# Reordering of the routing-index arithmetic, the shared-expert matmuls and the gather/scatter lag around the start of the expert units

A Trainium2 kernel in raw Bass, reviewed for correctness before it was run.

## The reference

~~~python
import numpy as np
import jax
import jax.numpy as jnp
def _softmax(x, axis=-1):
    return jax.nn.softmax(x, axis=axis)
def _gelu(x):
    return jax.nn.gelu(x, approximate=True)
def _silu(x):
    return jax.nn.silu(x)
def _sigmoid(x):
    return jax.nn.sigmoid(x)
def _layernorm(x, axis=-1, eps=1e-05):
    m = jnp.mean(x, axis=axis, keepdims=True)
    v = jnp.var(x, axis=axis, keepdims=True)
    return (x - m) / jnp.sqrt(v + eps)
def _scatter_add(tgt, idx, src, axis=0):
    return tgt.at[idx].add(src)
def _segment_sum(src, seg, n):
    return jax.ops.segment_sum(src, seg, n)
kernel_name = 'mk_seq_preln_d1_jaxref_r8_dd4255'
def setup_inputs(seed: int=0):
    np.random.seed(seed)
    _w = jnp.asarray
    def _L0_attn_setup():
        import jax, jax.numpy as jnp
        import numpy as np
        import math
        B_SZ, T, D_IN, D_OUT, N = (8, 512, 128, 128, 64)
        RMIN, RMAX, MAX_PHASE = (0.9, 1.0, 6.283)
        key = jax.random.key(seed)
        ks = jax.random.split(key, 9)
        x = jax.random.normal(ks[0], (B_SZ, T, D_IN), dtype=jnp.float32)
        u1 = jax.random.uniform(ks[1], (N,), dtype=jnp.float32)
        u2 = jax.random.uniform(ks[2], (N,), dtype=jnp.float32)
        nu_log = jnp.log(-0.5 * jnp.log(u1 * (RMAX + RMIN) * (RMAX - RMIN) + RMIN ** 2))
        theta_log = jnp.log(MAX_PHASE * u2)
        lam_mod = jnp.exp(-jnp.exp(nu_log))
        gamma_log = jnp.log(jnp.sqrt(1.0 - jnp.square(lam_mod)))
        B_re = jax.random.normal(ks[3], (N, D_IN), dtype=jnp.float32) / math.sqrt(2 * D_IN)
        B_im = jax.random.normal(ks[4], (N, D_IN), dtype=jnp.float32) / math.sqrt(2 * D_IN)
        C_re = jax.random.normal(ks[5], (D_OUT, N), dtype=jnp.float32) / math.sqrt(N)
        C_im = jax.random.normal(ks[6], (D_OUT, N), dtype=jnp.float32) / math.sqrt(N)
        D = jax.random.normal(ks[7], (D_OUT, D_IN), dtype=jnp.float32) / math.sqrt(D_IN)
        return {'x': x, 'nu_log': nu_log, 'theta_log': theta_log, 'gamma_log': gamma_log, 'B_re': B_re, 'B_im': B_im, 'C_re': C_re, 'C_im': C_im, 'D': D}
    _L0_attn_in = _L0_attn_setup()
    def _L0_ffn_setup():
        import jax, jax.numpy as jnp
        import numpy as np
        B, T, C = (2, 64, 128)
        I = 512
        E = 8
        K = 2
        key = jax.random.key(seed)
        ks = jax.random.split(key, 8)
        s = 0.02
        return {'x': jax.random.normal(ks[0], (B, T, C), jnp.float32), 'Wr1': jax.random.normal(ks[1], (C, C // 4), jnp.float32) * s, 'br1': jnp.zeros((C // 4,), jnp.float32), 'Wr2': jax.random.normal(ks[2], (C // 4, E), jnp.float32) * s, 'br2': jnp.zeros((E,), jnp.float32), 'Ws1': jax.random.normal(ks[3], (C, I), jnp.float32) * s, 'bs1': jnp.zeros((I,), jnp.float32), 'Ws2': jax.random.normal(ks[4], (I, C), jnp.float32) * s, 'bs2': jnp.zeros((C,), jnp.float32), 'We1': jax.random.normal(ks[5], (E, C, I), jnp.float32) * s, 'be1': jnp.zeros((E, I), jnp.float32), 'We2': jax.random.normal(ks[6], (E, I, C), jnp.float32) * s, 'be2': jnp.zeros((E, C), jnp.float32)}
    _L0_ffn_in = _L0_ffn_setup()
    _d = {'L0_attn_x': _L0_attn_in['x'], 'L0_attn_nu_log': _L0_attn_in['nu_log'], 'L0_attn_theta_log': _L0_attn_in['theta_log'], 'L0_attn_gamma_log': _L0_attn_in['gamma_log'], 'L0_attn_B_re': _L0_attn_in['B_re'], 'L0_attn_B_im': _L0_attn_in['B_im'], 'L0_attn_C_re': _L0_attn_in['C_re'], 'L0_attn_C_im': _L0_attn_in['C_im'], 'L0_attn_D': _L0_attn_in['D'], 'L0_ffn_Wr1': _L0_ffn_in['Wr1'], 'L0_ffn_br1': _L0_ffn_in['br1'], 'L0_ffn_Wr2': _L0_ffn_in['Wr2'], 'L0_ffn_br2': _L0_ffn_in['br2'], 'L0_ffn_Ws1': _L0_ffn_in['Ws1'], 'L0_ffn_bs1': _L0_ffn_in['bs1'], 'L0_ffn_Ws2': _L0_ffn_in['Ws2'], 'L0_ffn_bs2': _L0_ffn_in['bs2'], 'L0_ffn_We1': _L0_ffn_in['We1'], 'L0_ffn_be1': _L0_ffn_in['be1'], 'L0_ffn_We2': _L0_ffn_in['We2'], 'L0_ffn_be2': _L0_ffn_in['be2']}
    _x0 = _d['L0_attn_x']
    _d['L0_attn_x'] = jax.random.normal(jax.random.fold_in(jax.random.key(seed), 1), (2, 1024, 128), dtype=_x0.dtype)
    del _x0
    return _d
def reference(L0_attn_x, L0_attn_nu_log, L0_attn_theta_log, L0_attn_gamma_log, L0_attn_B_re, L0_attn_B_im, L0_attn_C_re, L0_attn_C_im, L0_attn_D, L0_ffn_Wr1, L0_ffn_br1, L0_ffn_Wr2, L0_ffn_br2, L0_ffn_Ws1, L0_ffn_bs1, L0_ffn_Ws2, L0_ffn_bs2, L0_ffn_We1, L0_ffn_be1, L0_ffn_We2, L0_ffn_be2):
    def _L0_attn_ref(x, nu_log, theta_log, gamma_log, B_re, B_im, C_re, C_im, D):
        import jax, jax.numpy as jnp
        import numpy as np
        import math
        B_SZ, T, D_IN, D_OUT, N = (8, 512, 128, 128, 64)
        RMIN, RMAX, MAX_PHASE = (0.9, 1.0, 6.283)
        lam = jnp.exp(-jnp.exp(nu_log) + 1j * jnp.exp(theta_log))
        gamma = jnp.exp(gamma_log)
        Bmat = B_re + 1j * B_im
        Bu = jnp.einsum('bti,ni->btn', x.astype(Bmat.dtype), Bmat) * gamma
        A = jnp.broadcast_to(lam, Bu.shape)
        def combine(e1, e2):
            a1, b1 = e1
            a2, b2 = e2
            return (a1 * a2, a2 * b1 + b2)
        _, states = jax.lax.associative_scan(combine, (A, Bu), axis=1)
        Cmat = C_re + 1j * C_im
        y = jnp.einsum('btn,on->bto', states, Cmat).real + jnp.einsum('bti,oi->bto', x, D)
        return y
    def _L0_ffn_ref(x, Wr1, br1, Wr2, br2, Ws1, bs1, Ws2, bs2, We1, be1, We2, be2):
        import jax, jax.numpy as jnp
        import numpy as np
        B, T, C = (2, 64, 128)
        I = 512
        E = 8
        K = 2
        Bb, Tt, Cc = x.shape
        xf = x.reshape(-1, Cc)
        logits = jax.nn.relu(xf @ Wr1 + br1) @ Wr2 + br2
        gates = jax.nn.softmax(logits, axis=-1)
        tg, ti = jax.lax.top_k(gates, K)
        tg = jax.nn.softmax(tg / K, axis=-1)
        out = jax.nn.silu(xf @ Ws1 + bs1) @ Ws2 + bs2
        for e in range(E):
            h = jax.nn.silu(xf @ We1[e] + be1[e]) @ We2[e] + be2[e]
            w = jnp.sum(tg * (ti == e), axis=-1)
            out = out + w[:, None] * h
        return out.reshape(Bb, Tt, Cc)
    x = L0_attn_x
    x = x + _L0_attn_ref(_layernorm(x, axis=-1), L0_attn_nu_log, L0_attn_theta_log, L0_attn_gamma_log, L0_attn_B_re, L0_attn_B_im, L0_attn_C_re, L0_attn_C_im, L0_attn_D)
    x = x + _L0_ffn_ref(_layernorm(x, axis=-1), L0_ffn_Wr1, L0_ffn_br1, L0_ffn_Wr2, L0_ffn_br2, L0_ffn_Ws1, L0_ffn_bs1, L0_ffn_Ws2, L0_ffn_bs2, L0_ffn_We1, L0_ffn_be1, L0_ffn_We2, L0_ffn_be2)
    return x
_drawn_inputs = setup_inputs
def setup_inputs(seed=0):
    import zlib
    import numpy as np
    out = dict(_drawn_inputs(seed))
    spreads = {'L0_ffn_br1': (0.0, 0.666),
     'L0_ffn_br2': (0.0, 0.1),
     'L0_ffn_bs1': (0.0, 0.566),
     'L0_ffn_bs2': (0.0, 0.1),
     'L0_ffn_be1': (0.0, 0.8),
     'L0_ffn_be2': (0.0, 0.1)}
    factors = {'L0_ffn_Wr1': 3.188}
    for name, (base, spread) in spreads.items():
        noise = np.random.default_rng([zlib.crc32(name.encode()), seed]).standard_normal(out[name].shape)
        drawn = base * np.exp(spread * noise) if base else spread * noise
        out[name] = jnp.asarray(drawn.astype(out[name].dtype))
    for name, factor in factors.items():
        out[name] = (out[name] * factor).astype(out[name].dtype)
    return out
~~~

## The kernel before

This version passed the check below.

Parts that the change does not touch are left out, as marked.

~~~python
from contextlib import ExitStack
import concourse.bass as bass
from concourse import mybir
F32 = mybir.dt.float32
F32R = mybir.dt.float32r
BF16 = mybir.dt.bfloat16
I32 = mybir.dt.int32
U32 = mybir.dt.uint32
ALU = mybir.AluOpType
ACT = mybir.ActivationFunctionType
AX = mybir.AxisListType
P = 128
TILES = 16
GROUPS = 4
TG = TILES // GROUPS
GT = TG * P
SEQ_GROUPS = 2
NS = 64
C = 128
I = 512
IC = I // P
E = 8
K = 2
R = 32
TOKENS = TILES * P
BLOCKS = K * TILES
UNITS = K * TOKENS // P + E - 1
RING = 3
AHEAD = 12
LAG = 7
ROUND = 12
ROUNDS = UNITS // ROUND
FINE = 32
COARSE = GT // FINE
OW2, OB1, OB2, WCOLS = I, 2 * I, 2 * I + IC, 2 * I + IC + C
EPS = 1e-5
WARM_UP = 5
TO_INT = 12582912.0
TWO_PI_HI, TWO_PI_LO = 6.28125, 0.0019353071795864769
PI_DOWN = 3.1415925
TOP_12 = 0xFFFFF000
assert LAG <= AHEAD and ROUND % RING == 0 and ROUND % AHEAD == 0 and UNITS % RING == 0
def seq_moe_kernel(nc, x, prm, bt, ct, dt, wr1, br1, wr2, shw, bs2, exw, be2, out):
    xn_dram = nc.dram_tensor("xn_rows", [TOKENS, C], F32, kind="Internal").ap()
    y_dram = nc.dram_tensor("y_rows", [K * TOKENS + UNITS * P, C], F32, kind="Internal").ap()
    with ExitStack() as ctx:
        def sb(name, shape, dtype=F32):
            return ctx.enter_context(nc.sbuf_tensor(name, shape, dtype))
        def sem(name):
            return ctx.enter_context(nc.semaphore(name))
        ident = sb("ident", [P, P])
        before = sb("before", [P, P], BF16)
        ones = sb("ones", [P, P], BF16)
        swap = sb("swap", [P, P])
        row_iota = sb("row_iota", [P, P], BF16)
        unit_iota = sb("unit_iota", [P, UNITS + 2])
        block_iota = sb("block_iota", [P, BLOCKS])
        part_iota = sb("part_iota", [P, 1])
        step_iota = sb("step_iota", [P, TOKENS // P])
        spare_iota = sb("spare_iota", [P, UNITS])
        rank_iota = sb("rank_iota", [P, E])
        restart = sb("restart", [P, E, BLOCKS])
        euler = sb("euler", [P, 1])
        inv_euler = sb("inv_euler", [P, 1])
        neg_half = sb("neg_half", [P, TG])
        sign = sb("sign", [P, 1])
        zeros = sb("zeros", [P, GT], BF16)
        half_pi = sb("half_pi", [P, 1])
        prm_s = sb("prm_s", [P, 3])
        bt_s = sb("bt_s", [P, 2, P])
        ct_s = sb("ct_s", [P, 2, C])
        cw = sb("cw", [P, 2, C])
        dt_s = sb("dt_s", [P, C])
        wr1_s = sb("wr1_s", [P, R])
        br1_s = sb("br1_s", [R, 1])
        wr2_s = sb("wr2_s", [R + 1, E])
        shw_s = sb("shw_s", [P, OB2])
        bs2_s = sb("bs2_s", [P, C])
        w1_parts = [sb(f"w1_part{n}", [P, I], F32R) for n in range(2)]
        exw_s = sb("exw_s", [P, E * WCOLS])
        pw = sb("pw", [P, 5])
        ang = sb("ang", [P, 8])
        steps = sb("steps", [P, FINE + COARSE + 1])
        angs = sb("angs", [P, 4, FINE + COARSE + 1])
        turns = sb("turns", [P, 2, FINE + COARSE + 1])
        pause = sb("pause", [P, 1])
        quiet = sb("quiet", [P, 2])
        cos = sb("cos", [P, GT])
        sin = sb("sin", [P, GT])
        cos_t = sb("cos_t", [P, GT])
        sin_t = sb("sin_t", [P, GT])
        carry = sb("carry", [P, P])
        fine, coarse = turns[:, :, 0:FINE], turns[:, :, FINE:]
        xs = sb("xs", [P, TILES, C])
        xn = sb("xn", [P, TILES, C])
        xnt = sb("xnt", [P, TOKENS])
        x1 = sb("x1", [P, TILES, C])
        acc = xs
        xn2t = sb("xn2t", [P, TOKENS])
        bn = sb("bn", [P, 2, TILES, 6])
        mv = sb("mv", [P, 2, TILES, 2])
        veps = sb("veps", [P, 2, TILES])
        rstd = sb("rstd", [P, 2, TILES])
        xsum, nmean, xsq, shift = (sb(n, [P, TILES]) for n in ("xsum", "nmean", "xsq", "shift"))
        t1 = sb("t1", [P, GROUPS, GT])
        t2 = sb("t2", [P, GROUPS, GT])
        zs = sb("zs", [P, GROUPS, GT])
        h1 = sb("h1", [R + 1, TOKENS])
        x_parts = [sb(f"x_part{n}", [P, GROUPS - 1, GT], F32R) for n in range(2)]
        lg = sb("lg", [P, TILES, E])
        lmax = sb("lmax", [P, TILES])
        gates = sb("gates", [P, TILES, E])
        rest = sb("rest", [P, TILES, E])
        pick = sb("pick", [P, TILES, E])
        gsum = sb("gsum", [P, TILES])
# ... lines 116 to 135 left out
        from_who = spot[:, BLOCKS * UNITS:3 * BLOCKS * UNITS].rearrange("p (j n u) -> p j n u", n=2, u=UNITS)
        inv = sb("inv", [P, UNITS])
        spare = sb("spare", [P, UNITS])
        dest = sb("dest", [P, UNITS])
        dest_u = sb("dest_u", [P, UNITS], U32)
        tok_i = sb("tok_i", [P, UNITS], U32)
        tok_u = sb("tok_u", [P, UNITS], U32)
        past = sb("past", [1, UNITS + 2, E])
        who = sb("who", [1, UNITS + 2])
# ... lines 145 to 152 left out
        bank = [ctx.enter_context(nc.psum_tensor(f"bank{i}", [P, GT], F32)) for i in range(8)]
        HB = bank[0:3]
        HU = [(bank[0], bank[7]), (bank[1], bank[6]), (bank[2], bank[5])]
        TB, YB = bank[3], bank[4]
        YF = (bank[5], bank[7])
        RH = (bank[6], bank[3])
        RB = bank[6]
        LB = bank[7]
        SB = (bank[5], YB, bank[6], bank[5])
# ... lines 162 to 169 left out
        acc_made, h1_done, h1_made, lg_done, xn_stored = (sem(n) for n in ("acc_made", "h1_done", "h1_made", "lg_done", "xn_stored"))
        dve, lmaxed, exped, wdiff, routed, prefixed, posed, who_made, rows_made, inv_done, idx_made = (
            sem(n) for n in ("dve", "lmaxed", "exped", "wdiff", "routed", "prefixed", "posed", "who_made", "rows_made", "inv_done", "idx_made"))
        blocks_made, parts_made = sem("blocks_made"), sem("parts_made")
        high_made, low_made = sem("high_made"), sem("low_made")
# ... lines 175 to 183 left out
        CONSTS = 22
        HALVES = (slice(0, BLOCKS // 2), slice(BLOCKS // 2, BLOCKS))
        DVE_ROWS = BLOCKS - 5
        y_view = y_dram[0:K * TOKENS, :].rearrange("(k i p) c -> p k i c", k=K, p=P)
        x_view = x.rearrange("b (i p) c -> p (b i) c", p=P)
        out_view = out.rearrange("b (i p) c -> p (b i) c", p=P)
        xn_view = xn_dram.rearrange("(i p) c -> p i c", p=P)
        def tiles(g):
            return slice(TG * g, TG * g + TG)
        def toks(g):
            return slice(GT * g, GT * g + GT)
# ... lines 195 to 229 left out
        def _(pool):
# ... lines 231 to 262 left out
            def start_acc(g):
# ... lines 264 to 266 left out
                pool.tensor_tensor(acc[:, tiles(g), :], x1[:, tiles(g), :],
                                   bs2_s[:, None, :].broadcast_to([P, TG, C]), ALU.add).then_inc(acc_made, 1)
            rstd_of(0, 0, rstd1, stats1)
            rstd_from_sums(1)
# ... lines 271 to 290 left out
            for t, n, step, base, cm in (
                (row_iota, P, 1, 0, 0), (unit_iota, UNITS + 2, 1, 0, 0), (block_iota, BLOCKS, 1, 1, 0),
                (part_iota, 1, 1, 0, 1), (step_iota, TOKENS // P, P, 0, 0),
                (spare_iota, UNITS, P, K * TOKENS + P, 1), (rank_iota, E, -1, E, 0),
            ):
                pool.iota(t[:], [[step, n]], base=base, channel_multiplier=cm,
# ... lines 297 to 320 left out
            for j in range(DVE_ROWS, BLOCKS):
                pool.tensor_scalar(in_row[:, j, :], row_iota[:], pr[:, j:j + 1], None, ALU.is_equal).then_inc(posed_by_pool, 1)
            def gather(u):
                b = u % AHEAD
                if u == 0:
                    pool.wait_ge(idx_made, 1)
                    pool.wait_ge(xn_stored, 16 * GROUPS)
                if u >= AHEAD:
                    pool.wait_ge(turned_x, u - AHEAD + 1)
                pool.indirect_dma_start(xg[:, b, :], None, xn_dram,
                                        bass.IndirectOffsetOnAxis(tok_u[:, u:u + 1], 0)).then_inc(gathered[b], 16)
            def scatter(u):
                b = u % RING
                if u == 0:
                    pool.wait_ge(idx_made, 2)
                pool.wait_ge(ys_made, u + 1)
                pool.indirect_dma_start(y_dram, bass.IndirectOffsetOnAxis(dest_u[:, u:u + 1], 0),
                                        ys[:, b, :], None).then_inc(scattered[b], 16)
            for u in range(UNITS + LAG):
                if u < UNITS:
                    gather(u)
                if u >= LAG:
                    scatter(u - LAG)
            for g in range(GROUPS - 1):
                pool.wait_ge(weighted, g + 1)
# ... lines 346 to 348 left out
        def _(act):
# ... lines 350 to 369 left out
            def sums(g):
                act.wait_ge(ld_x[g], 16)
                for i in range(TG * g, TG * g + TG):
                    ins = act.activation(xn[:, i, :], xs[:, i, :], ACT.Identity, accum_out=xsum[:, i:i + 1])
                ins.then_inc(act_steps, 1)
                act.wait_ge(act_steps, 2 * g - 1)
                act.activation(nmean[:, tiles(g)], xsum[:, tiles(g)], ACT.Copy, scale=-1.0 / C).then_inc(act_steps, 1)
            def squares(g):
                act.wait_ge(act_steps, 2 * g)
                for i in range(TG * g, TG * g + TG):
                    ins = act.activation(xn[:, i, :], xs[:, i, :], ACT.Square, bias=nmean[:, i:i + 1],
                                         accum_out=xsq[:, i:i + 1])
                ins.then_inc(squared, 1)
            def normalize(g):
                act.wait_ge(rstd1, g + 1)
                for i in range(TG * g, TG * g + TG):
                    ins = act.activation(xn[:, i, :], xs[:, i, :], ACT.Identity, bias=shift[:, i:i + 1],
                                         scale=rstd[:, 0, i:i + 1])
# ... lines 388 to 447 left out
            for g in range(GROUPS):
                act.wait_ge(ld_y[0][g], 16)
                for i in range(TG * g, TG * g + TG):
                    ins = act.activation(yk[0][:, i, :], yk[0][:, i, :], ACT.Copy, scale=wk[:, 0, i:i + 1])
                ins.then_inc(weighted, 1)
        @block.vector
        def _(v):
# ... lines 455 to 459 left out
            def stats(n, g, src, signal):
                for i in range(TG * g, TG * g + TG):
                    ins = v.bn_stats(bn[:, n, i, :], src[:, i, :])
                link(ins)
                for i in range(TG * g, TG * g + TG):
                    ins = v.bn_aggr(mv[:, n, i, :], bn[:, n, i, :])
                link(ins)
                v.tensor_scalar(veps[:, n, tiles(g)], mv[:, n, tiles(g), 1], EPS, None, ALU.add).then_inc(signal, 1)
            def normalize(n, g, src, ready, signal):
                v.wait_ge(ready, g + 1)
                for i in range(TG * g, TG * g + TG):
                    ins = v.tensor_scalar(xn[:, i, :], src[:, i, :], mv[:, n, i, 0:1], rstd[:, n, i:i + 1],
                                          ALU.subtract, ALU.mult)
# ... lines 473 to 480 left out
            v.wait_ge(powed, 1)
            link(v.tensor_scalar(ang[:, 0:1].bitcast(U32), pw[:, 0:1].bitcast(U32), TOP_12, None, ALU.bitwise_and))
            v.tensor_scalar(ang[:, 2:3], pw[:, 0:1], 0.15915494309189535, None, ALU.mult)
            link(v.tensor_tensor(ang[:, 1:2], pw[:, 0:1], ang[:, 0:1], ALU.subtract))
# ... lines 485 to 521 left out
            def scan(g):
                v.wait_ge(turned, 2 * g + 2)
                link(v.tensor_tensor(t1[:, g, :], t1[:, g, :], t2[:, g, :], ALU.add))
                start = 0.0
                if g % SEQ_GROUPS:
                    v.wait_ge(carried, g // SEQ_GROUPS + 1)
                    start = HB[2][:, 0:1]
                v.tensor_tensor_scan(zs[:, g, :], pw[:, 2:3].broadcast_to([P, GT]), t1[:, g, :], start,
                                     ALU.mult, ALU.add).then_inc(scanned, 1)
                v.wait_ge(scanned, g + 1)
                v.tensor_tensor(t1[:, g, :], cos[:], zs[:, g, :], ALU.mult).then_inc(u1_made, 1)
            def residual(g):
                v.wait_ge(y_done, g + 1)
                v.tensor_tensor(x1[:, tiles(g), :], xs[:, tiles(g), :],
                                YF[g % 2][:].rearrange("p (i c) -> p i c", c=C), ALU.add).then_inc(x1_made, 1)
                v.wait_ge(x1_made, g + 1)
                stats(1, g, x1, stats2)
            for g in range(GROUPS + 1):
                if g < GROUPS:
                    turn(g)
                    scan(g)
                    if g == 0:
                        make_carry()
                if 2 <= g < GROUPS:
                    normalize(1, g - 2, x1, rstd2, xn2_made)
                if 1 <= g <= GROUPS:
                    residual(g - 1)
            for g in (2, 3):
                normalize(1, g, x1, rstd2, xn2_made)
            v.wait_ge(ld_sh, 32)
            v.tensor_copy(w1_parts[0][:], shw_s[:, 0:I]).then_inc(high_made, 1)
            for g in range(1, GROUPS):
                v.wait_ge(xn2t_made, g + 1)
                v.tensor_copy(x_parts[0][:, g - 1, :], xn2t[:, toks(g)]).then_inc(high_made, 1)
            wide = [P, TILES, E]
            v.wait_ge(lg_done, GROUPS)
            lgp = LB[:, 0:TILES * E].rearrange("p (i e) -> p i e", e=E)
            link(v.tensor_reduce(lmax[:], lgp, AX.X, ALU.max))
            v.tensor_tensor(lg[:], lgp, lmax[:, :, None].broadcast_to(wide), ALU.subtract).then_inc(lmaxed, 1)
            v.wait_ge(exped, 1)
            v.wait_ge(cst, CONSTS)
            left = gates
            for k in range(K):
                link(v.tensor_reduce(top[:, k, :], left[:], AX.X, ALU.max))
                link(v.tensor_tensor(pick[:], left[:], top[:, k, :, None].broadcast_to(wide), ALU.is_equal))
                link(v.tensor_tensor(pick[:], pick[:], rank_iota[:, None, :].broadcast_to(wide), ALU.mult))
                link(v.tensor_reduce(key[:], pick[:], AX.X, ALU.max))
                ins = v.tensor_tensor(chosen[:, k, :, :], pick[:], key[:, :, None].broadcast_to(wide), ALU.is_equal)
                if k == 0:
                    link(ins)
                    link(v.scalar_tensor_tensor(rest[:], chosen[:, 0, :, :], -2.0, gates[:], ALU.mult, ALU.add))
                    left = rest
                else:
                    ins.then_inc(routed, 1)
            v.wait_ge(prefixed, 2)
            ps, tot = (RB[:, n * 256:n * 256 + 256] for n in (0, 1))
            by_block = [P, E, BLOCKS]
            link(v.tensor_tensor_scan(upto[:].rearrange("p e j -> p (e j)"), restart[:].rearrange("p e j -> p (e j)"),
                                      tot, 0.0, ALU.mult, ALU.add))
            v.tensor_tensor(posn[:], upto[:], tot.rearrange("p (e j) -> p e j", e=E), ALU.subtract)
            link(v.tensor_tensor(full[:], upto[:, :, BLOCKS - 1:BLOCKS].broadcast_to([P, E, 16]),
                                 step_iota[:, None, :].broadcast_to([P, E, 16]), ALU.is_gt))
            v.tensor_tensor(posn[:], posn[:], ps.rearrange("p (e j) -> p e j", e=E), ALU.add)
            link(v.tensor_reduce(unit_count[:, 1:], full[:], AX.X, ALU.add))
            link(v.tensor_tensor_scan(units_to[:], ones[:, 0:E + 1], unit_count[:], 0.0, ALU.mult, ALU.add))
            link(v.scalar_tensor_tensor(posn[:], units_to[:, 0:E, None].broadcast_to(by_block), float(P), posn[:],
                                        ALU.mult, ALU.add))
            link(v.tensor_tensor(posn[:], posn[:], chosen[:].rearrange("p k i e -> p e (k i)"), ALU.mult))
            link(v.tensor_reduce(pos[:], posn[:].rearrange("p e j -> p j e"), AX.X, ALU.add))
            link(v.tensor_copy(pos_i[:], pos[:]))
            v.tensor_scalar(pu_i[:], pos_i[:], 7, None, ALU.logical_shift_right)
            link(v.tensor_scalar(pr_i[:], pos_i[:], P - 1, None, ALU.bitwise_and))
            v.tensor_copy(pu[:], pu_i[:])
            link(v.tensor_copy(pr[:], pr_i[:]))
            for blocks in HALVES:
                per_unit = [P, BLOCKS // 2, UNITS]
                v.tensor_tensor(in_unit[:, blocks, :], pu[:, blocks, None].broadcast_to(per_unit),
                                unit_iota[:, None, 0:UNITS].broadcast_to(per_unit), ALU.is_equal).then_inc(rows_made, 1)
            for j in range(DVE_ROWS):
                v.tensor_scalar(in_row[:, j, :], row_iota[:], pr[:, j:j + 1], None, ALU.is_equal).then_inc(posed, 1)
            def add_shared(g):
                v.wait_ge(sh2, g + 1)
                v.wait_ge(acc_made, g + 1)
                v.tensor_tensor(acc[:, tiles(g), :], acc[:, tiles(g), :],
                                SB[g][:].rearrange("p (i c) -> p i c", c=C), ALU.add).then_inc(sh_added, 1)
            every = [1, UNITS + 2, E]
            link(v.tensor_tensor(past[:], units_to[0:1, None, 1:].broadcast_to(every),
                                 unit_iota[0:1, :, None].broadcast_to(every), ALU.is_le))
            link(v.tensor_reduce(who[:], past[:], AX.X, ALU.add))
            link(v.tensor_scalar(who[:], who[:], float(E - 1), float(WCOLS), ALU.min, ALU.mult))
            v.tensor_copy(who_i[:], who[:]).then_inc(who_made, 1)
            v.wait_ge(inv_done, 1)
            spot_of = [LB[:, P + n * UNITS:P + n * UNITS + UNITS] for n in range(2)]
            link(v.tensor_copy(inv[:], spot_of[0]))
            link(v.scalar_tensor_tensor(dest[:], spot_of[1], float(P), inv[:], ALU.mult, ALU.add))
            link(v.tensor_scalar(tok_i[:], dest[:], float(TOKENS - P), None, ALU.add))
            v.tensor_scalar(tok_u[:], tok_i[:], TOKENS - 1, None, ALU.bitwise_and).then_inc(idx_made, 1)
            link(v.scalar_tensor_tensor(spare[:], spot_of[1], 0.0, spare_iota[:], ALU.is_equal, ALU.mult))
            link(v.scalar_tensor_tensor(dest[:], dest[:], -float(P), spare[:], ALU.add, ALU.add))
            v.tensor_copy(dest_u[:], dest[:]).then_inc(idx_made, 1)
            def set_weights(off, b):
                v.tensor_copy(wring[:, b, :], exw_s[:, bass.ds(off, WCOLS)]).then_inc(w_set, 1)
            def take_x(u, b):
                v.wait_ge(turned_x, u + 1)
                v.tensor_copy(xgt[:, b, :], TB[:, 0:P]).then_inc(xgt_made, 1)
            def take_y(u, b, landed):
                v.wait_ge(s2_done, u + 1)
                if landed is not None:
                    v.wait_ge(scattered[b], landed)
                v.tensor_tensor(ys[:, b, :], YB[:, 0:C], wring[:, b, OB2:], ALU.add).then_inc(ys_made, 1)
            regs = [v.alloc_register(f"offset{n}") for n in range(ROUND + 2)]
            def offsets(u, n):
                v.load(regs[0:n], who_i[0:1, bass.ds(u, n)])
                return [v.snap(r, min_val=0, max_val=(E - 1) * WCOLS) for r in regs[0:n]]
            def unit(u, n, landed, off):
                if n + 1 < UNITS:
                    take_x(u + 1, (n + 1) % RING)
                if n:
                    take_y(u - 1, (n - 1) % RING, landed)
                if off is not None:
                    if n:
                        v.wait_ge(ys_made, u)
                    set_weights(off, (n + 2) % RING)
            def landed(n):
                return 16 * ((n - 1) // RING) if n > RING else None
            v.wait_ge(ld_ex, 32)
            v.wait_ge(who_made, 1)
            offs = offsets(0, ROUND + 2)
            set_weights(offs[0], 0)
            take_x(0, 0)
            set_weights(offs[1], 1)
            add_shared(2)
            add_shared(1)
            unit(0, 0, None, offs[2])
            add_shared(0)
            unit(1, 1, landed(1), offs[3])
            v.tensor_tensor(wtmp[:, 0, :], top[:, 1, :], top[:, 0, :], ALU.subtract)
            link(v.tensor_reduce(gsum[:], gates[:], AX.X, ALU.add))
            link(v.reciprocal(ginv[:], gsum[:]))
            v.tensor_tensor(wtmp[:, 0, :], wtmp[:, 0, :], ginv[:], ALU.mult).then_inc(wdiff, 1)
            for u in range(2, ROUND):
                unit(u, u, landed(u), offs[u + 2])
            v.wait_ge(exped, 2)
            v.tensor_scalar(wk[:, 0, :], wtmp[:, 1, :], -0.5, 0.5, ALU.mult, ALU.add)
            v.tensor_scalar(wk[:, 1, :], wtmp[:, 1, :], 0.5, 0.5, ALU.mult, ALU.add).then_inc(wk_made, 1)
            with v.Fori(1, ROUNDS) as r:
                offs = offsets(r * ROUND + 2, ROUND)
                for n in range(ROUND):
                    per_round = 16 * ROUND // RING
                    unit(r * ROUND + n, ROUND + n, r * per_round + (landed(ROUND + n) - per_round), offs[n])
            offs = offsets(ROUND * ROUNDS + 2, UNITS - ROUND * ROUNDS - 2) + [None, None]
            for u in range(ROUND * ROUNDS, UNITS):
                unit(u, u, landed(u), offs[u - ROUND * ROUNDS])
            take_y(UNITS - 1, (UNITS - 1) % RING, landed(UNITS))
            v.wait_ge(wk_made, 1)
            for g in range(GROUPS):
                if g == GROUPS - 2:
                    add_shared(GROUPS - 1)
                if g == GROUPS - 1:
                    v.wait_ge(weighted, g + 1)
                    v.wait_ge(sh_added, GROUPS)
                    link(v.tensor_tensor(acc[:, tiles(g), :], acc[:, tiles(g), :], yk[0][:, tiles(g), :], ALU.add))
                v.wait_ge(ld_y[1][g], 16)
                for i in range(TG * g, TG * g + TG):
                    ins = v.scalar_tensor_tensor(acc[:, i, :], yk[1][:, i, :], wk[:, 1, i:i + 1], acc[:, i, :],
                                                 ALU.mult, ALU.add)
                ins.then_inc(added, 1)
        @block.tensor
        def _(pe):
            def transposes(dst, src, g, ready, signal):
                pe.wait_ge(ready, g + 1)
                for i in range(TG):
                    ins = pe.transpose(dst[:, i * P:i * P + P], src[:, TG * g + i, :], ident[:])
                ins.then_inc(signal, 1)
            def first_turn(g):
                if g:
                    pe.wait_ge(xnt_made, g)
                transposes(TB, xn, g, xn1_made, t1_done)
            def second_turn(g):
                if g:
                    pe.wait_ge(xn2t_made, g)
                transposes(YB, xn, g, xn2_made, t2_done)
            def inputs(g):
                pe.wait_ge(xnt_made, g + 1)
                for n in range(2):
                    if g:
                        pe.wait_ge(turned, 2 * (g - 1) + n + 1)
                    pe.matmul(HB[n][:], bt_s[:, n, :], xnt[:, toks(g)], start=True, stop=True).then_inc(bu_done, 1)
            def y_part(g, i):
                return YF[g % 2][:, i * C:i * C + C]
            def direct(g):
                if g >= 2:
                    pe.wait_ge(x1_made, g - 1)
                if g == 0:
                    pe.wait_ge(ld_c, 32)
                for i in range(TG):
                    pe.matmul(y_part(g, i), xnt[:, GT * g + i * P:GT * g + i * P + P], dt_s[:],
                              start=(i == 0), stop=False)
            def outputs(g):
                if g == 0:
                    pe.wait_ge(tabled, 2)
                for n, (part, made) in enumerate(((t1, u1_made), (t2, u2_made))):
                    pe.wait_ge(made, g + 1)
                    for i in range(TG):
                        ins = pe.matmul(y_part(g, i), part[:, g, i * P:i * P + P], cw[:, n, :],
                                        start=False, stop=(n == 1 and i == TG - 1))
                ins.then_inc(y_done, 1)
            def router(g):
                pe.wait_ge(xn2t_made, g + 1)
                if g == 0:
                    pe.wait_ge(ld_r, 48)
                elif g == 1:
                    pe.wait_ge(xnt_made, GROUPS)
                else:
                    pe.wait_ge(h1_made, g - 1)
                pe.matmul(RH[g % 2][0:R, :], wr1_s[:], xn2t[:, toks(g)], start=True, stop=True).then_inc(h1_done, 1)
            def logits(g):
                if g == 0:
                    pe.wait_ge(zeroed, 2)
                    pe.wait_ge(x1_made, GROUPS)
                pe.wait_ge(h1_made, g + 1)
                for i in range(TG * g, TG * g + TG):
                    ins = pe.matmul(LB[:, i * E:i * E + E], h1[:, i * P:i * P + P], wr2_s[:], start=True, stop=True)
                ins.then_inc(lg_done, 1)
            def turn_over(g):
# ... lines 747 to 750 left out
            def shared_1(n):
# ... lines 752 to 770 left out
                ins.then_inc(sh1, 1)
            def shared_2(g, tiles=range(TG)):
                pe.wait_ge(sh_act, IC * (g + 1))
                if g == 0:
# ... lines 775 to 777 left out
                for i in tiles:
                    for c in range(IC):
                        ins = pe.matmul(SB[g][:, i * C:i * C + C], hs[:, g % 2, c, i * P:i * P + P],
                                        shw_s[:, OW2 + c * C:OW2 + c * C + C], start=(c == 0), stop=(c == IC - 1))
                if tiles[-1] == TG - 1:
                    ins.then_inc(sh2, 1)
            pe.wait_ge(zeroed, 1)
            with pe.Fori(0, WARM_UP):
                for _ in range(4):
                    pe.matmul(LB[:], zeros[:, 0:P], zeros[:], start=True, stop=True)
            pe.wait_ge(cst, 8)
            first_turn(0)
# ... lines 790 to 809 left out
            outputs(3)
            second_turn(1)
            shared_1(1)
            router(1)
            logits(0)
            shared_1(2)
            second_turn(2)
            logits(1)
            second_turn(3)
            router(2)
            router(3)
            logits(2)
            logits(3)
            for n in range(3, 6):
                shared_1(n)
            shared_2(0, range(2))
            pe.wait_ge(cst, CONSTS)
            pe.wait_ge(routed, 1)
            rows = chosen[:].rearrange("p k i e -> p e (k i)")
            for n, lhs in enumerate((before, ones)):
                pe.matmul(RB[:, n * 256:n * 256 + 256], lhs[:], rows, start=True, stop=True).then_inc(prefixed, 1)
            for n in (6, 7):
                shared_1(n)
            shared_2(0, range(2, TG))
            for n in (8, 9):
                shared_1(n)
            shared_2(1, range(2))
            for j in range(BLOCKS):
                if j % (BLOCKS // 2) == 0:
                    half = j // (BLOCKS // 2)
                    pe.wait_ge(parts_made, half + 1)
                    pe.wait_ge(blocks_made, half + 1)
                if j < DVE_ROWS:
                    pe.wait_ge(posed, j + 1)
                else:
                    pe.wait_ge(posed_by_pool, j + 1 - DVE_ROWS)
                ins = pe.matmul(LB[:, P:P + 2 * UNITS], in_row[:, j, :], from_who[:, j, :, :].rearrange("p n u -> p (n u)"),
                                start=(j == 0), stop=(j == BLOCKS - 1))
                if j == 7 or j == 15:
                    shared_1(10 + j // 8)
                if j == 15:
                    shared_2(1, range(2, 3))
            ins.then_inc(inv_done, 1)
            shared_2(1, range(3, TG))
            def turn_x(u, n, landed):
                pe.wait_ge(gathered[n % AHEAD], landed)
                if n:
                    pe.wait_ge(xgt_made, u)
                else:
                    pe.wait_ge(h1_made, GROUPS)
                pe.transpose(TB[:, 0:P], xg[:, n % AHEAD, :], ident[:]).then_inc(turned_x, 1)
            def up(u, n):
                b = n % RING
                if n == 0:
                    pe.wait_ge(sh_act, IC * (GROUPS - 1))
                elif n == 1:
                    pe.wait_ge(sh_added, 1)
                elif n == 2:
                    pe.wait_ge(sh_added, 3)
                pe.wait_ge(w_set, u + 1)
                pe.wait_ge(xgt_made, u + 1)
                for c in range(IC):
                    ins = pe.matmul(HU[b][c // 2][:, c % 2 * P:c % 2 * P + P], wring[:, b, c * P:c * P + P],
                                    xgt[:, b, :], start=True, stop=True)
                    if c % 2:
                        ins.then_inc(s1_done, 1)
            def down(u, n):
                b = n % RING
                if n:
                    pe.wait_ge(ys_made, u)
                else:
                    pe.wait_ge(sh_added, 2)
                for c in range(IC):
                    pe.wait_ge(h_made, u * IC + c + 1)
                    ins = pe.matmul(YB[:, 0:C], he[:, b, c, :], wring[:, b, OW2 + c * C:OW2 + c * C + C],
                                    start=(c == 0), stop=(c == IC - 1))
                ins.then_inc(s2_done, 1)
            def unit(u, n, landed):
                if n + 1 < UNITS:
                    turn_x(u + 1, n + 1, landed)
                up(u, n)
                if n:
                    down(u - 1, n - 1)
            def landed(n):
                return 16 * (n // AHEAD + 1)
            shared_2(2, range(2))
            turn_x(0, 0, landed(0))
            shared_2(2, range(2, TG))
            for u in range(ROUND):
                unit(u, u, landed(u + 1))
            with pe.Fori(1, ROUNDS) as r:
                for n in range(ROUND):
                    per_round = 16 * ROUND // AHEAD
                    unit(r * ROUND + n, ROUND + n, r * per_round + (landed(ROUND + n + 1) - per_round))
            for u in range(ROUND * ROUNDS, UNITS):
                unit(u, u, landed(u + 1))
            down(UNITS - 1, UNITS - 1)
            for n in range(IC * (GROUPS - 1), IC * GROUPS):
                shared_1(n)
            shared_2(GROUPS - 1)
def kernel(**inputs):
    import numpy as np
    import concourse.bacc as bacc
    from concourse.bass_utils import run_bass_kernel_spmd
    a = {name.replace("L0_", ""): np.asarray(value) for name, value in inputs.items()}
    def down(w):
        return w.reshape(IC, P, C).transpose(1, 0, 2).reshape(P, IC * C)
    arrays = {
        "x": a["attn_x"],
        "prm": np.tile(np.stack([a["attn_nu_log"], a["attn_theta_log"], a["attn_gamma_log"]], 1), (2, 1)),
        "bt": np.stack([np.concatenate([a["attn_B_re"], a["attn_B_im"]]).T,
                        np.concatenate([a["attn_B_im"], a["attn_B_re"]]).T], 1),
        "ct": np.stack([np.concatenate([a["attn_C_re"], a["attn_C_im"]], 1).T,
                        np.concatenate([a["attn_C_im"], a["attn_C_re"]], 1).T], 1),
        "dt": a["attn_D"].T,
        "wr1": a["ffn_Wr1"],
        "br1": a["ffn_br1"][:, None],
        "wr2": np.concatenate([a["ffn_Wr2"], a["ffn_br2"][None]]),
        "shw": np.concatenate([a["ffn_Ws1"], down(a["ffn_Ws2"]), a["ffn_bs1"].reshape(IC, P).T], 1),
        "bs2": a["ffn_bs2"][None],
        "exw": np.stack([np.concatenate([a["ffn_We1"][e], down(a["ffn_We2"][e]), a["ffn_be1"][e].reshape(IC, P).T], 1)
                         for e in range(E)], 1),
        "be2": a["ffn_be2"][None],
    }
    nc = bacc.Bacc("TRN2", target_bir_lowering=False, num_devices=1)
    feeds, aps = {}, []
    for name, value in arrays.items():
        feeds[f"in_{name}"] = np.ascontiguousarray(value)
        aps.append(nc.dram_tensor(f"in_{name}", value.shape, mybir.dt.from_np(value.dtype), kind="ExternalInput").ap())
    shape = a["attn_x"].shape
    aps.append(nc.dram_tensor("out_x", shape, F32, kind="ExternalOutput").ap())
    seq_moe_kernel(nc, *aps)
    r = run_bass_kernel_spmd(nc, [feeds], core_ids=[0])
    return r.results[0]["out_x"]
~~~

## The change

The change aims to start the first row gathers sooner. The vector engine now computes the token indices `tok_u` as soon as the inversion matmuls finish, ahead of the expert-offset arithmetic. The scatter destinations `dest_u` are not needed until the first expert output exists, so they move behind the first unit and the shared-expert additions. The tensor engine finishes all of `shared_2(2)` before `turn_x(0)` while the gathers are in flight, and `LAG` grows to 8 so that one more gather is queued before the first scatter.

~~~diff
--- before.py
+++ after.py
@@ -26,9 +26,9 @@
 BLOCKS = K * TILES
 UNITS = K * TOKENS // P + E - 1
 RING = 3
 AHEAD = 12
-LAG = 7
+LAG = 8
 ROUND = 12
 ROUNDS = UNITS // ROUND
 FINE = 32
 COARSE = GT // FINE
@@ -603,23 +603,20 @@
                 v.wait_ge(sh2, g + 1)
                 v.wait_ge(acc_made, g + 1)
                 v.tensor_tensor(acc[:, tiles(g), :], acc[:, tiles(g), :],
                                 SB[g][:].rearrange("p (i c) -> p i c", c=C), ALU.add).then_inc(sh_added, 1)
+            v.wait_ge(inv_done, 1)
+            spot_of = [LB[:, P + n * UNITS:P + n * UNITS + UNITS] for n in range(2)]
+            link(v.tensor_copy(inv[:], spot_of[0]))
+            link(v.scalar_tensor_tensor(dest[:], spot_of[1], float(P), inv[:], ALU.mult, ALU.add))
+            link(v.tensor_scalar(tok_i[:], dest[:], float(TOKENS - P), None, ALU.add))
+            v.tensor_scalar(tok_u[:], tok_i[:], TOKENS - 1, None, ALU.bitwise_and).then_inc(idx_made, 1)
             every = [1, UNITS + 2, E]
             link(v.tensor_tensor(past[:], units_to[0:1, None, 1:].broadcast_to(every),
                                  unit_iota[0:1, :, None].broadcast_to(every), ALU.is_le))
             link(v.tensor_reduce(who[:], past[:], AX.X, ALU.add))
             link(v.tensor_scalar(who[:], who[:], float(E - 1), float(WCOLS), ALU.min, ALU.mult))
             v.tensor_copy(who_i[:], who[:]).then_inc(who_made, 1)
-            v.wait_ge(inv_done, 1)
-            spot_of = [LB[:, P + n * UNITS:P + n * UNITS + UNITS] for n in range(2)]
-            link(v.tensor_copy(inv[:], spot_of[0]))
-            link(v.scalar_tensor_tensor(dest[:], spot_of[1], float(P), inv[:], ALU.mult, ALU.add))
-            link(v.tensor_scalar(tok_i[:], dest[:], float(TOKENS - P), None, ALU.add))
-            v.tensor_scalar(tok_u[:], tok_i[:], TOKENS - 1, None, ALU.bitwise_and).then_inc(idx_made, 1)
-            link(v.scalar_tensor_tensor(spare[:], spot_of[1], 0.0, spare_iota[:], ALU.is_equal, ALU.mult))
-            link(v.scalar_tensor_tensor(dest[:], dest[:], -float(P), spare[:], ALU.add, ALU.add))
-            v.tensor_copy(dest_u[:], dest[:]).then_inc(idx_made, 1)
             def set_weights(off, b):
                 v.tensor_copy(wring[:, b, :], exw_s[:, bass.ds(off, WCOLS)]).then_inc(w_set, 1)
             def take_x(u, b):
                 v.wait_ge(turned_x, u + 1)
@@ -653,8 +650,11 @@
             add_shared(2)
             add_shared(1)
             unit(0, 0, None, offs[2])
             add_shared(0)
+            link(v.scalar_tensor_tensor(spare[:], spot_of[1], 0.0, spare_iota[:], ALU.is_equal, ALU.mult))
+            link(v.scalar_tensor_tensor(dest[:], dest[:], -float(P), spare[:], ALU.add, ALU.add))
+            v.tensor_copy(dest_u[:], dest[:]).then_inc(idx_made, 1)
             unit(1, 1, landed(1), offs[3])
             v.tensor_tensor(wtmp[:, 0, :], top[:, 1, :], top[:, 0, :], ALU.subtract)
             link(v.tensor_reduce(gsum[:], gates[:], AX.X, ALU.add))
             link(v.reciprocal(ginv[:], gsum[:]))
@@ -891,11 +891,10 @@
                 if n:
                     down(u - 1, n - 1)
             def landed(n):
                 return 16 * (n // AHEAD + 1)
-            shared_2(2, range(2))
+            shared_2(2)
             turn_x(0, 0, landed(0))
-            shared_2(2, range(2, TG))
             for u in range(ROUND):
                 unit(u, u, landed(u + 1))
             with pe.Fori(1, ROUNDS) as r:
                 for n in range(ROUND):
~~~

## The check

The check is the build for the chip, then a run in the instruction-level simulator with its race detector on. The run must end, and the outputs must be finite and agree with the reference within bounds. The ways it can end:

A. it passes
B. a data race: two accesses to the same memory (SBUF, PSUM or DRAM) that nothing orders, a PSUM bank conflict among them
C. a semaphore race: a wait that different increments can meet, or an increment or clear that is not ordered with a wait and can change what the wait sees
D. deadlock or hang: instructions wait on each other for ever, whether the build finds the cycle, the simulator stops, or the run times out
E. NaN or inf turns up in an output or on the way
F. wrong values: finite, but they differ from the reference by more than the check allows
G. a read of memory that was never written or still holds another tile's data, or an access out of bounds
H. the build refuses the kernel: no space, an operand or instruction that the hardware rules do not allow, or a check of the builder such as low-precision accumulation
I. the chip stops the program with an error

## The review, before the run

**PSUM bank 7, the riskiest place.** `LB = bank[7]` receives the inversion result in `LB[:, P:P + 2 * UNITS]`. UNITS is 2·2048/128 + 7 = 39, so `spot_of[0]` is columns 128–166 and `spot_of[1]` is columns 167–205.

The same bank is an expert accumulator: `HU = [(bank[0], bank[7]), ...]`. In `up(0)`, b is 0. The chunks c = 2 and c = 3 go to `HU[0][1][:, c % 2 * P:c % 2 * P + P]`, which is bank 7 columns 0–127 and 128–255. The c = 3 matmul covers all of `spot_of[1]`.

Before the change, both uses of `spot_of[1]` came ahead of `set_weights(offs[0], 0)` on the vector queue. Both were linked, so they had completed. `up(0)` waits `w_set >= 1`, and that wait also protected the bank.

After the change, the read `v.scalar_tensor_tensor(spare[:], spot_of[1], 0.0, spare_iota[:], ...)` comes after `unit(0, 0, None, offs[2])` and `add_shared(0)`.

- The waits of `up(0)` are `sh_act >= 12`, `w_set >= 1` and `xgt_made >= 1`. The vector engine meets the last two with `set_weights(offs[0], 0)` and `take_x(0, 0)`, both well before the moved read. Nothing makes the PE wait for the read.
- In the other direction, the vector waits ahead of the read are `turned_x >= 2`, `sh2` and `acc_made`. `turn_x(1)` comes before `up(0)` in PE order, so `turned_x >= 2` says nothing about `up(0)`. The first vector wait that depends on `up(0)` is `s2_done >= 1` in `take_y(0)`, inside `unit(1)`, after the read.

The PE write and the vector read of bank 7 columns 167–205 are therefore unordered. By the Trainium skill's PSUM page, two engines in one bank and quadrant at once is also a collision.

The timing is bad too. After `turned_x` reaches 2, the PE goes straight to four 128-column matmuls. The vector engine still has `take_x(1)`, a 1156-column `set_weights` and a 512-column `add_shared(0)` to run.

If the overwritten values were read, `is_equal 0.0` would be false almost everywhere. Empty slots would then get dest = 0 − 128 + 0 = −128 instead of a spare row, which spoils the scatter. The unordered access comes before that.

**Other buffers.**
- `dest`: `tok_i` reads it through a link before the later rewrite. Safe.
- `tok_u`, `dest_u`: `idx_made` reaches 1 and then 2 from one engine in order. `gather(0)` waits 1 and `scatter(0)` waits 2. Safe.
- `who_i`: it still waits `who_made` before `offsets`. Safe.
- Banks 6, 4 and 5: `up(1)` waits `sh_added >= 1`, `down(0)` waits 2 and `up(2)` waits 3. These match the order `add_shared(2)`, `(1)`, `(0)`. Safe.

**LAG = 8.** The assert holds, since 8 ≤ 12.
- `take_y(v)` needs scatter v−3, which Pool issues after gather v+5. That gather needs at most `turn_x(v-7)`, already past.
- `turn_x(k)` needs gather k, issued after scatter k−9, whose output is older than `down(k-3)`.
- There is no cycle. The ring counts for `gathered` and `scattered` do not depend on LAG.

**PE order.** `shared_2(2)` in one piece waits for the same `sh_act >= 12` as its first half did. `add_shared(2)` still finds `sh2 >= 3`. Moving `dest_u` before `unit(1)` cannot starve `scatter(0)`, because `ys_made >= 1` comes later anyway. No hang.

**Build.** No new shapes, dtypes or allocations. `spot_of` is still defined before its later use.

The least trusted place is the late read of `spot_of[1]` against `up(0)`.

A 3%, B 90%, C 1%, D 1%, E 0.5%, F 2.5%, G 1.5%, H 0.2%, I 0.3%

Forecast: B

## The result

The version failed with a data race.

~~~text
PsumBankConflict: PSUM bank conflict (core 0): DVE READ(bank7) and the earlier PE WRITE(bank7) both use PSUM bank 7, partitions 0-31, and nothing orders them: the earlier instruction is PE instruction #246 and engine DVE is only synchronized with PE instructions through #242. Two engines may not access one 2048-byte PSUM bank within the same 32-partition quadrant at the same time, reads included and whether or not their bytes overlap (here partitions 0-127 on PE and 0-127 on DVE): the bank is one single-ported RAM per partition and the hardware does not arbitrate. On trn2 the NEFF runs to completion and NRT reports TRAINIUM_NC_ERROR_TYPE_PSUM_COLLISION (NRT_EXEC_COMPLETED_WITH_ERR, code 1004), a colliding read can return corrupted data and a colliding Activation or DVE write is mostly dropped; measured for every pairing of a PE write, an Activation read or write and a DVE read or write in one block, clean across quadrants and across banks. Order the two with a semaphore wait, or put them on different banks. (neuron-cc's scheduler fences such pairs, in a pass concourse does not run; Tile serializes the accesses to each PSUM bank.)
Prior Instruction I-2050 :  PE Matmult out=[dt.float32@bank7_set+128:[[512, 128], [1, 128]]] in=[dt.float32@xgt_set:[[384, 128], [1, 128]], dt.float32@wring_set+384:[[3468, 128], [1, 128]]] start_tensor_calc=True stop_tensor_calc=True tile_size=(128, 128) tile_position=(0, 0)  update:S[s1_done]++1
Current Instruction I-1280 : DVE TensorScalarPtr out=[dt.float32@spare_set:[[39, 128], [1, 39]]] in=[dt.float32@bank7_set+167:[[512, 128], [1, 39]], 0, dt.float32@spare_iota_set:[[39, 128], [1, 39]]] op0=AluOpType.is_equal reverse0=False op1=AluOpType.mult reverse1=False apply_transpose=False is_tensor_scalar_addr=False is_scalar_tensor_tensor=True is_tensor_tensor_scan=False negate_second_output=False  update:S[dve]++1
  F
~~~

## The repair

A later version passed the same check. Against the failing version:

~~~diff
--- before.py
+++ after.py
@@ -645,19 +645,19 @@
             v.wait_ge(who_made, 1)
             offs = offsets(0, ROUND + 2)
             set_weights(offs[0], 0)
             take_x(0, 0)
             set_weights(offs[1], 1)
             add_shared(2)
             add_shared(1)
             unit(0, 0, None, offs[2])
             add_shared(0)
-            link(v.scalar_tensor_tensor(spare[:], spot_of[1], 0.0, spare_iota[:], ALU.is_equal, ALU.mult))
+            link(v.scalar_tensor_tensor(spare[:], dest[:], 0.0, spare_iota[:], ALU.is_equal, ALU.mult))
             link(v.scalar_tensor_tensor(dest[:], dest[:], -float(P), spare[:], ALU.add, ALU.add))
             v.tensor_copy(dest_u[:], dest[:]).then_inc(idx_made, 1)
             unit(1, 1, landed(1), offs[3])
             v.tensor_tensor(wtmp[:, 0, :], top[:, 1, :], top[:, 0, :], ALU.subtract)
             link(v.tensor_reduce(gsum[:], gates[:], AX.X, ALU.add))
             link(v.reciprocal(ginv[:], gsum[:]))
             v.tensor_tensor(wtmp[:, 0, :], wtmp[:, 0, :], ginv[:], ALU.mult).then_inc(wdiff, 1)
             for u in range(2, ROUND):
                 unit(u, u, landed(u), offs[u + 2])
~~~

## Why

**The bank is shared.** `LB = bank[7]` holds the inversion result, and `HU = [(bank[0], bank[7]), ...]` makes bank 7 an accumulator of expert unit 0. UNITS is 2·2048/128 + 7 = 39 and P is 128, so `spot_of[1]` starts at column 128 + 39 = 167 and is 39 columns long. That is the tool's `bank7_set+167` with count 39, read into `spare_set`.

**The write.** In `up(u, n)` with b = 0, the chunk c = 3 writes `HU[0][1][:, 128:256]`. The tool prints `bank7_set+128` with 128 columns. Its weight operand `wring_set+384` is slot 0 at 3·128, and `xgt_set` starts at slot 0, so b = 0 and c = 3. This is unit 0: the next unit with b = 0 is unit 3, which cannot run before the vector queue has passed `unit(1, ...)`, placed after the read. The write covers columns 128–255, so it overwrites all of `spot_of[1]`.

**Why nothing orders them.** `up(0)` waits for `sh_act`, `w_set` >= 1 and `xgt_made` >= 1. The last two come from `set_weights(offs[0], 0)` and `take_x(0, 0)`. Before the change, the `spare` instruction stood ahead of both on the vector queue and was linked, so `w_set` also handed bank 7 to the PE. The change moved it behind `unit(0, 0, None, offs[2])` and `add_shared(0)`. The hand-over signal is now given while one read is still to come.

In the other direction, the newest PE work the vector engine has waited for is `turn_x(1)`, through `take_x` in `unit(0, ...)`. `unit` on the PE issues `turn_x(u + 1, ...)` and then `up(u, n)` with its four matmuls. If only PE array instructions are numbered, #242 is that transpose and #243 to #246 are c = 0 to 3, which fits the message.

**The repair.** It changes one operand: `spot_of[1]` becomes `dest[:]` in the `spare` instruction. The last vector read of the inversion result is then `v.scalar_tensor_tensor(dest[:], spot_of[1], ...)`, linked and ahead of `set_weights(offs[0], 0)`. The `w_set` wait of `up(0)` covers bank 7 again.

The test keeps its meaning. `dest` is 128·`spot_of[1]` + `spot_of[0]`. `block_iota` starts at 1, so a filled slot should have `spot_of[1]` >= 1 and `dest` > 0, while an empty slot has 0 in both. `dest` lives in SBUF, and every access to it in the printed code is on the vector queue. This removes the late PSUM access itself, so it is a cure, and the repaired version passed the check.

`LAG = 8`, the early `tok_u`, the undivided `shared_2(2)` and the late `dest_u` all remain in the passing version. By that run none of them is a fault in itself; what failed is the read of `spot_of[1]` that moved along with `dest_u`.

**Not settled.** The lines that build `from_who` and the body of `link` are left out, so the equivalence of the two tests rests on the iota bases and on the passing run. No run shows which values the failing read would have delivered.

## On a chip

Yes, it can do harm. The Trainium skill's PSUM page states that a PE write and a vector read in one bank and quadrant at once raise a collision error with status 1004 and can corrupt the read, and by the code a read that merely comes after the matmul finds expert products where the block numbers were. How the two fall in time on a chip is not shown.

## The review in hindsight

The review was right in cause and letter. The step that decided it was to list the second owner of bank 7 (`HU[0][1]`) and compare the waits of `up(0)` with the new place of the read: "The vector engine meets the last two with `set_weights(offs[0], 0)` and `take_x(0, 0)`, both well before the moved read."

It also checked the reverse direction, noting that "`turn_x(1)` comes before `up(0)` in PE order, so `turned_x >= 2` says nothing about `up(0)`". The tool's words that DVE is synchronized only through #242 confirm this. The predicted c = 3 matmul and columns 167–205 match the two printed instructions. One slip does not touch the verdict: the first vector wait that depends on `up(0)` is `turned_x >= 3` in the `take_x` of `unit(1)`, since `turn_x(2)` follows `up(0)` in PE order; it stands ahead of `s2_done >= 1` and still comes after the read. The consequence it worked out for empty slots, dest = −128, stays unconfirmed because the check stopped at the conflict.

## What to carry to other kernels

When a PSUM read is moved later on its engine's queue, find every other use of that bank and the wait that lets the next writer in. A semaphore raised for another purpose, such as `w_set` or `xgt_made` here, may also have been handing over the bank, and it stops doing so when a read slips behind its increment. Check by bank and quadrant rather than by column, and if SBUF already holds a value that gives the same test and has not been rewritten since, consider reading that instead of holding the bank longer.
